# A change to a kernel

A Trainium2 kernel in Tile for eight cores. Each change is traced through the code before it is run; then its result is given, and at the end why.

## The inputs

From the reference program:

~~~python
kernel_name = 'mk_adj_resnorm_d2_adj_128_1c81bb'
~~~

The reference program's inputs, by name, type and shape, before any split over the cores:

~~~text
x: bfloat16 [2708, 128]
adj: bfloat16 [2708, 2708]
L0_gnn_msg_w: bfloat16 [128, 256]
L0_gnn_msg_b: bfloat16 [128]
L0_gnn_upd_w: bfloat16 [128, 256]
L0_gnn_upd_b: bfloat16 [128]
L0_gnn_ln_w: bfloat16 [128]
L0_gnn_ln_b: bfloat16 [128]
L1_gnn_Wq: bfloat16 [128, 128]
L1_gnn_bq: bfloat16 [128]
L1_gnn_Wk: bfloat16 [128, 128]
L1_gnn_bk: bfloat16 [128]
L1_gnn_Wv: bfloat16 [128, 128]
L1_gnn_bv: bfloat16 [128]
L1_gnn_Ws: bfloat16 [128, 128]
L1_gnn_bs: bfloat16 [128]
L1_gnn_Wb: bfloat16 [384, 1]
~~~

## The kernel

This version passes the check below. Parts that the changes do not touch are left out, as marked.

~~~python
import contextlib
import numpy as np
import ml_dtypes
import concourse.bass as bass
import concourse.tile as tile
from concourse import mybir
BF = mybir.dt.bfloat16
F32 = mybir.dt.float32
U16 = mybir.dt.uint16
I16 = mybir.dt.int16
I32 = mybir.dt.int32
U8 = mybir.dt.uint8
A = mybir.AluOpType
AX = mybir.AxisListType
ACT = mybir.ActivationFunctionType
N = 2708
D = 128
NC = 8
R = 339
P = 113
T = 3
LAST = N - R
DUP = 7 * R - LAST
COLS = NC * R
SEG = 170
NSEG = 16
K = 24
NE = 8
E = NE * 128
ECAP = 1020
LMAX = 60.0
H, C = 4, 32
def input_shard_spec():
    return {}
def kernel(tc, ins, outs):
# ... lines 36 to 49 left out
    cparts = dict(
        ident=np.eye(128, dtype=f),
        r16=(pp[:, None] % 16 == pp[None, :] % 16).astype(f),
        maskg2=np.concatenate([maskg, 256 * maskg], 1),
# ... lines 54 to 68 left out
    with contextlib.ExitStack() as es:
# ... lines 70 to 74 left out
        def small():
            return ps_s.tile([128, 512], F32, name="ps_small")
        def big():
            return ps_b.tile([128, 512], F32, name="ps_big")
        def acc():
            return ps_a.tile([128, 512], F32, name="ps_acc")
        keyb = [cpool.tile([128, N], F32, name=f"key{t}") for t in range(2)]
        key = [keyb[t % 2][0:P] for t in range(T)]
        wide = cpool.tile([128, N], F32, name="wide")
        iotae = cpool.tile([P, E], I16, name="iotae")
        pexp = cpool.tile([128, 1], F32, name="pexp")
        CH = [(0, 4 * SEG), (4 * SEG, 8 * SEG), (8 * SEG, N)]
        def key_cols(t, c0, c1):
            lo = key[t][:].bitcast(U16).rearrange("p (c two) -> p c two", two=2)[:, :, 0]
            nc.gpsimd.iota(lo[:, c0:c1], pattern=[[1, c1 - c0]], base=c0 + (DUP if c0 >= 7 * R else 0), channel_multiplier=0)
# ... lines 90 to 95 left out
        adjb = [cpool.tile([128, N], BF, name=f"adj{t}") for t in range(T)]
        adjt = [a[0:P] for a in adjb]
        cbf = cpool.tile([128, cw], BF, name="cbf")
        xall = cpool.tile([P, NC, T, D], BF, name="xall")
        xo = cpool.tile([P, T, D], BF, name="xo")
        own = cpool.tile([P, T], F32, name="own")
        wmu = cpool.tile([128, 2, 256], BF, name="wmu")
        eidx = cpool.tile([128, NE], F32, name="eidx")
        w1 = cpool.tile([128, 5, 128], BF, name="w1")
        brow = cpool.tile([128, 7, 128], BF, name="brow")
        nc.vector.memset(brow[:], 0.0)
        bcol = cpool.tile([128, 3], BF, name="bcol")
        bc = cpool.tile([P, 5, 128], BF, name="bc")
# ... lines 109 to 123 left out
        for i, n in ((0, "Wq"), (1, "Wk"), (4, "Wv"), (3, "Ws")):
            nc.sync.dma_start(out=w1[:, i], in_=ins["L1_gnn_" + n][:, :])
        for i, n in ((0, "L0_gnn_msg_b"), (1, "L0_gnn_upd_b"), (2, "L1_gnn_bq"), (5, "L1_gnn_bs"), (3, "L1_gnn_bk"), (6, "L1_gnn_bv")):
            nc.sync.dma_start(out=brow[0:1, i], in_=ins[n][:].unsqueeze(0))
# ... lines 128 to 138 left out
        trii1 = cv["trii"][:, P - 1:P]
        ident, headsel = cv["ident"], cv["headsel"]
        steps = []
        def at(when, fn, *args):
            steps.append((when, len(steps), fn, args))
        def emit():
            for _, _, fn, args in sorted(steps, key=lambda e: e[:2]):
                fn(*args)
            steps.clear()
        V, S, G, PE = nc.vector, nc.scalar, nc.gpsimd, nc.tensor
        def lnorm_stats(src, name):
            st = wk.tile([P, nc.vector.BN_STATS_DIM], F32, name=name + "_st")
            mv = wk.tile([P, nc.vector.BN_AGGR_DIM], F32, name=name + "_mv")
            rs = wk.tile([P, 1], F32, name=name + "_rs")
            nc.vector.bn_stats(out=st[:], in_=src)
            nc.vector.bn_aggr(out=mv[:], in_=st[:])
            nc.gpsimd.tensor_scalar(out=rs[:], in0=mv[:, 1:2], scalar1=1e-5, scalar2=None, op0=A.add)
            nc.gpsimd.tensor_tensor(out=rs[:], in0=rs[:], in1=pexp[0:P], op=A.pow)
            return mv, rs
        fj = cpool.tile([P, N], BF, name="fj")
        cneg = cpool.tile([128, 2], F32, name="cneg")
        nc.vector.memset(cneg[:, 1:2], -LMAX)
        x1T = cpool.tile([128, T, 128], BF, name="x1T")
        nc.vector.memset(x1T[:, :, P:128], 0.0)
        lflag = cpool.tile([H, 1], BF, name="lflag")
        M = [cpool.tile([P, E], BF, name=f"M{t}") for t in range(T)]
        MT = [cpool.tile([128, NE, P], BF, name=f"MT{t}") for t in range(T)]
        MTa = [cpool.tile([128, NE, P], BF, name=f"MTa{t}") for t in range(T)]
        idxl = [cpool.tile([128, NE * 8], U16, name=f"idxl{t}") for t in range(T)]
        aii = [cpool.tile([P, 1], F32, name=f"aii{t}") for t in range(T)]
        dia = [cpool.tile([P, P], BF, name=f"dia{t}") for t in range(T)]
        W = 3 * K + 3
        tab = [cpool.tile([P, W], BF, name=f"tab{t}") for t in range(T)]
        rid = cpool.tile([P, 1], F32, name="rid")
# ... lines 173 to 175 left out
        cand = [cpool.tile([P, NSEG * 8], F32, name=f"cand{t}") for t in range(T)]
        deg = cpool.tile([P, T], F32, name="deg")
        ncap = cpool.tile([P, T], F32, name="ncap")
        sel = [cpool.tile([128, NE, 3], BF, name=f"sel{t}") for t in range(T)]
        selb = [cpool.tile([128, NE, W], BF, name=f"selb{t}") for t in range(T)]
        top = [cpool.tile([P, K], F32, name=f"top{t}") for t in range(T)]
        def halves(a, ty):
            return a[:].bitcast(ty).rearrange("p (k two) -> p k two", two=2)
        def key_copy(t, c0, c1, eng=S):
            (S.copy if eng is S else eng.tensor_copy)(out=halves(key[t], BF)[:, c0:c1, 1], in_=adjt[t][:, c0:c1])
        def seg_max(t, s):
            V.max(out=cand[t][:, 8 * s:8 * s + 8], in_=key[t][:, s * SEG:min(N, (s + 1) * SEG)])
        cnd = [cpool.tile([P, NSEG * 8], F32, name=f"cnd{t}") for t in range(T)]
        off = [cpool.tile([P, 2], F32, name=f"off{t}") for t in range(T)]
        dist = [cpool.tile([P, E], BF, name=f"dist{t}") for t in range(2)]
        po_t, kb_t, ohk_t, prod_t, rhs_t, pi_t, pq_t = {}, {}, {}, {}, {}, {}, {}
        def edge_chain(t, w):
            val = halves(top[t], BF)[:, :, 1]
            def c_cnd():
                V.scalar_tensor_tensor(out=cnd[t][:], in0=halves(cand[t], U16)[:, :, 0], scalar=own[:, t:t + 1], in1=cand[t][:], op0=A.not_equal, op1=A.mult)
            def c_max(k):
                V.max(out=top[t][:, 8 * k:8 * k + 8], in_=cnd[t][:])
            def c_rep(k):
                V.match_replace(out=cnd[t][:], in_to_replace=top[t][:, 8 * k:8 * k + 8], in_values=cnd[t][:], imm_value=0.0)
            def c_deg():
                vj = wk.tile([P, K], F32, name="vj")
                V.tensor_scalar(out=vj[:], in0=val, scalar1=0.0, scalar2=0.0, op0=A.is_gt, op1=A.add, accum_out=deg[:, t:t + 1])
            def c_degb():
                degb = po_t[t, 0] = wk.tile([P, 1], BF, name="degb")
                V.tensor_copy(out=degb[:], in_=deg[:, t:t + 1])
            def c_pre():
                degb = po_t[t, 0]
                po = po_t[t] = small()
                PE.matmul(po[0:P, 1:2], lhsT=cv["nsum"][0:P, 0:P], rhs=degb[:], start=True, stop=True)
                PE.matmul(po[0:P, 0:1], lhsT=cv["tri"][0:P, 0:P], rhs=degb[:], start=True, stop=True)
            def c_tab():
                b8 = top[t][:].bitcast(U8).rearrange("p (k four) -> p four k", four=4)
                G.tensor_copy(out=tab[t][:, 0:2 * K].rearrange("p (b k) -> p b k", b=2), in_=b8[:, 0:2, :])
                G.tensor_copy(out=tab[t][:, 2 * K:3 * K], in_=val)
            def c_off():
                V.tensor_copy(out=off[t][:], in_=po_t[t][0:P, 0:2])
            def c_off16():
                off16 = wk.tile([P, 1], U16, name="off16")
                V.tensor_copy(out=off16[:], in_=off[t][:, 0:1])
                V.tensor_copy(out=tab[t][:, 3 * K:3 * K + 2], in_=off16[:].bitcast(U8))
            def c_dist(h):
                S.activation(out=dist[t % 2][:, h * 512:(h + 1) * 512], in_=iotae[:, h * 512:(h + 1) * 512], func=ACT.Abs, bias=off[t][:, 1:2])
            def c_m(h):
                V.tensor_scalar(out=M[t][:, h * 512:(h + 1) * 512], in0=dist[t % 2][:, h * 512:(h + 1) * 512], scalar1=deg[:, t:t + 1], scalar2=None, op0=A.is_lt)
            def c_sel(h):
                pq = big()
                for i in range(4):
                    j = 4 * h + i
                    PE.matmul(pq[:, i * W:(i + 1) * W], lhsT=M[t][:, j * 128:(j + 1) * 128], rhs=tab[t][:], start=True, stop=True)
                S.copy(out=selb[t][:, 4 * h:4 * h + 4].rearrange("p a b -> p (a b)"), in_=pq[:, 0:4 * W])
            def c_kk():
                kk = kb_t[t, 0] = wk.tile([128, NE], F32, name="kk")
                V.scalar_tensor_tensor(out=kk[:], in0=selb[t][:, :, 3 * K + 1], scalar=-256.0, in1=eidx[:], op0=A.mult, op1=A.add)
            def c_kb():
                kb = kb_t[t] = wk.tile([128, NE], BF, name="kb")
                V.tensor_tensor(out=kb[:], in0=kb_t[t, 0][:], in1=selb[t][:, :, 3 * K], op=A.subtract)
            def c_ohk():
                ohk = ohk_t[t] = wk.tile([128, NE, K], BF, name="ohk")
                V.tensor_tensor(out=ohk[:], in0=cv["iotak"].unsqueeze(1).to_broadcast([128, NE, K]),
                                in1=kb_t[t][:].unsqueeze(2).to_broadcast([128, NE, K]), op=A.is_equal)
            def c_prod():
                prod = prod_t[t] = wk.tile([128, NE, 3, K], BF, name="prod")
                V.tensor_tensor(out=prod[:], in0=selb[t][:, :, 0:3 * K].rearrange("p i (b k) -> p i b k", b=3),
                                in1=ohk_t[t][:].unsqueeze(2).to_broadcast([128, NE, 3, K]), op=A.mult)
            def c_sum():
                with nc.allow_low_precision("one nonzero term a sum"):
                    V.tensor_reduce(out=sel[t][:], in_=prod_t[t][:], axis=AX.X, op=A.add)
            def c_rhs():
                rhs2 = rhs_t[t] = wk.tile([128, 2, NE, 8], BF, name="rhs2")
                V.tensor_tensor(out=rhs2[:], in0=sel[t][:, :, 0:2].rearrange("p i b -> p b i").unsqueeze(3).to_broadcast([128, 2, NE, 8]),
                                in1=cv["maskg2"].rearrange("p (b g) -> p b g", b=2).unsqueeze(2).to_broadcast([128, 2, NE, 8]), op=A.mult)
            def c_idx():
                pi = small()
                for b in range(2):
                    PE.matmul(pi[:, 0:NE * 8], lhsT=cv["r16"], rhs=rhs_t[t][:, b].rearrange("p a b -> p (a b)"), start=(b == 0), stop=(b == 1))
                V.tensor_copy(out=idxl[t][:], in_=pi[:, 0:NE * 8])
# ... lines 257 to 281 left out
        def mt_build(t, h):
            pt = big()[:].bitcast(BF)
            for i in range(4):
                PE.transpose(pt[:, i * 114:i * 114 + P], M[t][:, (4 * h + i) * 128:(4 * h + i + 1) * 128], ident[0:P, 0:P])
            S.copy(out=MT[t][:, 4 * h:4 * h + 4], in_=pt[:, 0:4 * 114].rearrange("k (s p) -> k s p", s=4)[:, :, 0:P])
        def mta_build(t, eng, h0, h1):
            eng.tensor_tensor(out=MTa[t][:, h0:h1], in0=MT[t][:, h0:h1], in1=sel[t][:, h0:h1, 2].unsqueeze(2).to_broadcast([128, h1 - h0, P]), op=A.mult)
        def diagonal(t):
            cdj = wk.tile([P, NSEG * 8], F32, name="cdj")
            V.scalar_tensor_tensor(out=cdj[:], in0=halves(cand[t], U16)[:, :, 0], scalar=own[:, t:t + 1], in1=halves(cand[t], BF)[:, :, 1],
                                   op0=A.is_equal, op1=A.mult, accum_out=aii[t][:])
            S.mul(out=dia[t][:], in_=ident[0:P, 0:P], mul=aii[t][:])
        NG = 4 * T
        NF = NG + 3 * T
        fl = cpool.tile([P, NF + 2 * T], F32, name="fl")
        flb = cpool.tile([P, NF + 2 * T], BF, name="flb")
        fs = cpool.tile([1, 2], F32, name="fs")
        def negatives(t, i):
            n = N // 4
            V.tensor_scalar(out=fj[:, i * n:(i + 1) * n], in0=adjt[t][:, i * n:(i + 1) * n], scalar1=0.0, scalar2=0.0, op0=A.min, op1=A.add,
                            accum_out=fl[:, 4 * t + i:4 * t + i + 1])
        def row_flags(t):
            cval = halves(cand[t], BF)[:, :, 1]
            o = NG + 3 * t
            S.activation(out=fj[:, 0:NSEG], in_=cval[:, 7::8], func=ACT.Sign, accum_out=fl[:, o:o + 1])
            S.activation(out=fj[:, 0:NSEG * 8], in_=cval, func=ACT.Sign, accum_out=fl[:, o + 1:o + 2])
            S.activation(out=fl[:, o + 2:o + 3], in_=off[t][:, 1:2], func=ACT.Relu, scale=-1.0, bias=ncap[:, t:t + 1])
            S.activation(out=fl[:, NF + t:NF + t + 1], in_=aii[t][:], func=ACT.Sign)
        def edge_caps():
            G.tensor_scalar(out=ncap[:], in0=deg[:], scalar1=-2.0 * ECAP, scalar2=None, op0=A.add)
        def core_flag():
            S.copy(out=fl[:, NF + T:NF + 2 * T], in_=deg[:])
            S.activation(out=flb[:, 0:NG], in_=fl[:, 0:NG], func=ACT.Sign, scale=-1.0)
            S.copy(out=flb[:, NG:NF + 2 * T], in_=fl[:, NG:NF + 2 * T])
            pf = small()
            PE.matmul(pf[0:1, 0:NF + 2 * T], lhsT=trii1[0:P], rhs=flb[:], start=True, stop=True)
            S.activation(out=fj[0:1, 0:2 * T], in_=pf[0:1, NF:NF + 2 * T], func=ACT.Copy, scale=-1.0, accum_out=fs[:, 0:1])
            S.activation(out=fj[0:1, 0:NF], in_=pf[0:1, 0:NF], func=ACT.Copy, accum_out=fs[:, 1:2])
            S.activation(out=yo[0:1, T * D:T * D + 1], in_=fs[:, 1:2], func=ACT.Sign, bias=fs[:, 0:1])
        G0 = [cpool.tile([128, E], BF, name=f"G0_{t}") for t in range(T)]
        for t in range(T):
            nc.vector.memset(G0[t][:, ECAP:E], 0.0)
        aggT = cpool.tile([128, T, 128], BF, name="aggT")
        nc.vector.memset(aggT[:, :, P:128], 0.0)
        x1 = cpool.tile([P, T, D], BF, name="x1")
        xb = cpool.tile([P, T, D], F32, name="xb")
        dT = cpool.tile([128, COLS], BF, name="dT")
        wT = cpool.tile([128, 4, 128], BF, name="wT")
        xoT = cpool.tile([128, T, 128], BF, name="xoT")
        nc.vector.memset(xoT[:, :, P:128], 0.0)
        s_sb = cpool.tile([P, T, D], BF, name="s_sb")
        gd = cpool.tile([P, T, D], BF, name="gd")
        def weights(w):
            pw = small()[:].bitcast(BF)
            for i in range(2):
                PE.transpose(pw[:, i * 128:(i + 1) * 128], wmu[:, w, i * 128:(i + 1) * 128], ident)
            S.copy(out=wT[:, 2 * w:2 * w + 2].rearrange("p a b -> p (a b)"), in_=pw[:, 0:256])
        def own_xT():
            px = small()[:].bitcast(BF)
            for t in range(T):
                PE.transpose(px[:, t * 114:t * 114 + P], xo[:, t, :], ident[0:P, 0:P])
            S.copy(out=xoT[:, :, 0:P], in_=px[:, 0:342].rearrange("k (t p) -> k t p", t=T)[:, :, 0:P])
        def own_s():
            psx = small()
            for t in range(T):
                o = psx[:, t * D:(t + 1) * D]
                PE.matmul(o, lhsT=xoT[:, t], rhs=wT[:, 0], start=True, stop=False)
                PE.matmul(o, lhsT=cv["row0"], rhs=brow[:, 0], start=False, stop=True)
            S.copy(out=s_sb[:].rearrange("p t d -> p (t d)"), in_=psx[0:P, 0:T * D])
        def own_d_msg():
            psd = small()
            for t in range(T):
                o = psd[:, t * D:(t + 1) * D]
                PE.matmul(o, lhsT=ident[0:P, :], rhs=s_sb[:, t], start=True, stop=False)
                PE.matmul(o, lhsT=xoT[:, t], rhs=wT[:, 1], start=False, stop=True)
            S.activation(out=gd[:].rearrange("p t d -> p (t d)"), in_=psd[0:P, 0:T * D], func=ACT.Gelu)
        xt_t = {}
        def d_xT(s):
            pt = big()[:].bitcast(BF)
            xt = xt_t[s] = wk.tile([128, 2 * T, P], BF, name="xt")
            for i in range(2 * T):
                PE.transpose(pt[:, i * 114:i * 114 + P], xall[:, s + i // T, i % T, :], ident[0:P, 0:P])
            S.copy(out=xt[:], in_=pt[:, 0:6 * 114].rearrange("k (s p) -> k s p", s=2 * T)[:, :, 0:P])
        def d_rows(s, h):
            pd = big()
            PE.matmul(pd[:, 0:R], lhsT=wT[:, 1], rhs=xt_t[s][:, h * T:(h + 1) * T], start=True, stop=True)
            S.copy(out=dT[:, (s + h) * R:(s + h + 1) * R].rearrange("k (p t) -> k t p", t=T),
                   in_=pd[:, 0:R].rearrange("k (t p) -> k t p", t=T))
        def w_prep():
            G.tensor_copy(out=w1[:, 2].rearrange("k (c h) -> k c h", h=H), in_=w1[:, 4].rearrange("k (h c) -> k c h", h=H))
            G.tensor_copy(out=brow[0:1, 4].rearrange("k (c h) -> k c h", h=H), in_=brow[0:1, 6].rearrange("k (h c) -> k c h", h=H))
        def x_bias():
            for t in range(T):
                G.tensor_tensor(out=xb[:, t], in0=xo[:, t], in1=bc[:, 1], op=A.add)
        pa_t, pm_t = {}, {}
        pp_t = {}
        def l0_pre(t, h):
            pm = pp_t[t, h] = big()
            for i in range(4):
                j = 4 * h + i
                PE.matmul(pm[:, i * D:(i + 1) * D], lhsT=M[t][:, j * 128:(j + 1) * 128], rhs=s_sb[:, t], start=(i == 0), stop=False)
        def l0_msg(t, h):
            msg = pm_t[t, h] = wk.tile([128, 4, D], BF, name=f"msg{h}")
            if (t, h) not in pp_t:
                l0_pre(t, h)
            pm = pp_t[t, h]
            for i in range(4):
                j = 4 * h + i
                PE.matmul(pm[:, i * D:(i + 1) * D], lhsT=G0[t][:, j * 128:(j + 1) * 128], rhs=ident, start=False, stop=(i == 3))
            S.activation(out=msg[:].rearrange("p a b -> p (a b)"), in_=pm[:], func=ACT.Gelu)
        def l0_agg(t, h):
            if h == 0:
                pa_t[t] = acc()
            for i in range(4):
                PE.matmul(pa_t[t][:, 0:P], lhsT=pm_t[t, h][:, i], rhs=MTa[t][:, 4 * h + i], start=(h == 0 and i == 0), stop=False)
            if h == 1:
                PE.matmul(pa_t[t][:, 0:P], lhsT=gd[:, t], rhs=dia[t][:], start=False, stop=True)
                S.copy(out=aggT[:, t, 0:P], in_=pa_t[t][:, 0:P])
        h_t = [cpool.tile([P, D], F32, name=f"h{t}") for t in range(T)]
        st_t = {}
        def u_gelu(t):
            pu = small()
            o = pu[:, 0:D]
            PE.matmul(o, lhsT=xoT[:, t], rhs=wT[:, 2], start=True, stop=False)
            PE.matmul(o, lhsT=cv["row0"], rhs=brow[:, 1], start=False, stop=False)
            PE.matmul(o, lhsT=aggT[:, t], rhs=wT[:, 3], start=False, stop=True)
            S.activation(out=h_t[t][:], in_=pu[0:P, 0:D], func=ACT.Gelu)
        def u_add(t):
            V.tensor_tensor(out=h_t[t][:], in0=h_t[t][:], in1=xo[:, t], op=A.add)
        def u_stats(t, n):
            st = st_t[t, n] = wk.tile([P, V.BN_STATS_DIM], F32, name=f"st{n}")
            V.bn_stats(out=st[:], in_=h_t[t][:])
        def u_aggr(t, n):
            mv = st_t[t, n, "mv"] = wk.tile([P, V.BN_AGGR_DIM], F32, name=f"mv{n}")
            V.bn_aggr(out=mv[:], in_=st_t[t, n][:])
        def u_rstd(t, n):
            rs = st_t[t, n, "rs"] = wk.tile([P, 1], F32, name=f"rs{n}")
            (V if t == T - 1 else G).tensor_scalar(out=rs[:], in0=st_t[t, n, "mv"][:, 1:2], scalar1=1e-5, scalar2=None, op0=A.add)
            G.tensor_tensor(out=rs[:], in0=rs[:], in1=pexp[0:P], op=A.pow)
        def u_ln1a(t):
            V.scalar_tensor_tensor(out=h_t[t][:], in0=h_t[t][:], scalar=st_t[t, 0, "mv"][:, 0:1], in1=bc[:, 0], op0=A.subtract, op1=A.mult)
        def u_ln1b(t):
            V.scalar_tensor_tensor(out=h_t[t][:], in0=h_t[t][:], scalar=st_t[t, 0, "rs"][:], in1=xb[:, t], op0=A.mult, op1=A.add)
        def u_ln2(t):
            V.tensor_scalar(out=x1[:, t], in0=h_t[t][:], scalar1=st_t[t, 1, "mv"][:, 0:1], scalar2=st_t[t, 1, "rs"][:], op0=A.subtract, op1=A.mult)
        def u_out(t):
            pt = small()[:].bitcast(BF)
            PE.transpose(pt[:, 0:P], x1[:, t], ident[0:P, 0:P])
            V.tensor_copy(out=x1T[:, t, 0:P], in_=pt[:, 0:P])
        def layer0(t, m0, m1, a0, a1, g, u, r1, r2):
            at(m0, l0_msg, t, 0)
            at(m1, l0_msg, t, 1)
            at(a0, l0_agg, t, 0)
            at(a1, l0_agg, t, 1)
            at(g, u_gelu, t)
            if u is None:
                at(r1, u_rstd, t, 0)
                at(r2, u_rstd, t, 1)
                return
            for when, fn_, a in ((u, u_add, ()), (u + .3, u_stats, (0,)), (u + .65, u_aggr, (0,)), (r1, u_rstd, (0,)), (u + .75, u_ln1a, ()),
                                 (r1 + .8, u_ln1b, ()), (r1 + 1.2, u_stats, (1,)), (r1 + 1.5, u_aggr, (1,)), (r2, u_rstd, (1,)), (r2 + .8, u_ln2, ()), (r2 + 1.2, u_out, ())):
                at(when, fn_, t, *a)
        xg = cpool.tile([128, T, NC, P], BF, name="xg")
        q = cpool.tile([P, T, D], BF, name="q")
        kvo = cpool.tile([P, T, 2 * D], BF, name="kvo")
        lii = cpool.tile([P, T, H], F32, name="lii")
        pvd = cpool.tile([P, T, D + H], BF, name="pvd")
        zb = cpool.tile([P, T], F32, name="zb")
        xrh = cpool.tile([P, T, D], F32, name="xrh")
        xs = cpool.tile([P, T, D], F32, name="xs")
        wa = cpool.tile([P, D], F32, name="wa")
        wb = cpool.tile([P, D], F32, name="wb")
        bcf = cpool.tile([128, 2], F32, name="bcf")
        kv = cpool.tile([128, COLS], F32, name="kv")
        kvb = kv[:].bitcast(BF).rearrange("k (s p t two) -> k s p t two", s=NC, t=T, two=2)
        yo = cpool.tile([P, T * D + 1], BF, name="yo")
        V.memset(yo[:, T * D:T * D + 1], 0.0)
        G1 = [cpool.tile([128, E], F32, name=f"G1_{t}") for t in range(T)]
        for t in range(T):
            nc.vector.memset(G1[t][:, ECAP:E], 0.0)
        nb = cpool.tile([128, 4], BF, name="nb")
        nn = cpool.tile([H, 4], F32, name="nn")
        ex = cpool.tile([H, 4], F32, name="ex")
        V.memset(ex[:, 0:2], 0.125)
        V.memset(ex[:, 2:4], 0.5)
        lab = [cpool.tile([128, D], F32, name=f"lab{i}") for i in range(2)]
        labb = [cpool.tile([128, D], BF, name=f"labb{i}") for i in range(2)]
        lna = cpool.tile([128, 2], F32, name="lna")
        def lb_gram():
            pw = small()
            for i in range(2):
                PE.matmul(pw[:, i * D:(i + 1) * D], lhsT=w1[:, i], rhs=w1[:, i], start=True, stop=True)
            for i in range(2):
                S.copy(out=lab[i][:], in_=pw[:, i * D:(i + 1) * D])
        def lb_mask():
            blk = headsel.unsqueeze(2).to_broadcast([128, H, C])
            for i in range(2):
                G.tensor_tensor(out=labb[i][:].rearrange("p (h c) -> p h c", h=H), in0=lab[i][:].rearrange("p (h c) -> p h c", h=H), in1=blk, op=A.mult)
                b = bcol[:, 2 - 2 * i:3 - 2 * i]
                G.tensor_tensor(out=nb[:, 2 + i:3 + i], in0=b, in1=b, op=A.mult)
        def lb_square():
            pw = small()
            for i in range(2):
                PE.matmul(pw[:, i * D:(i + 1) * D], lhsT=labb[i][:], rhs=labb[i][:], start=True, stop=True)
            for i in range(2):
                S.activation(out=lab[i][:], in_=pw[:, i * D:(i + 1) * D], func=ACT.Square, accum_out=lna[:, i:i + 1])
            S.copy(out=nb[:, 0:2], in_=lna[:])
        def lb_norm():
            pw = small()
            PE.matmul(pw[0:H, 0:4], lhsT=headsel, rhs=nb[:], start=True, stop=True)
            S.copy(out=nn[:], in_=pw[0:H, 0:4])
        def lb_bound():
            G.tensor_tensor(out=nn[:], in0=nn[:], in1=ex[:], op=A.pow)
            G.tensor_scalar(out=nn[:, 0:2], in0=nn[:, 0:2], scalar1=float(np.sqrt(D)), scalar2=None, op0=A.mult)
            G.tensor_tensor(out=nn[:, 0:2], in0=nn[:, 0:2], in1=nn[:, 2:4], op=A.add)
            G.tensor_tensor(out=nn[:, 0:1], in0=nn[:, 0:1], in1=nn[:, 1:2], op=A.mult)
        def lb_flag():
            S.activation(out=nn[:, 1:2], in_=nn[:, 0:1], func=ACT.Relu, bias=cneg[0:H, 1:2], scale=float(1.1 / np.sqrt(C)))
            S.activation(out=lflag[:], in_=nn[:, 1:2], func=ACT.Sign)
        ff = cpool.tile([1, 2], F32, name="ff")
        fi = cpool.tile([1, 1], I32, name="fi")
        def flag_count():
            pf = small()
            PE.matmul(pf[0:1, 0:NC], lhsT=trii1[0:P], rhs=yg12[:, :, 2 * D], start=True, stop=True)
            PE.matmul(pf[0:1, NC:NC + 1], lhsT=trii1[0:H], rhs=lflag[:], start=True, stop=True)
            S.activation(out=fj[0:1, 0:NC + 1], in_=pf[0:1, 0:NC + 1], func=ACT.Copy, accum_out=ff[:, 0:1])
            G.tensor_copy(out=fi[:], in_=ff[:, 0:1])
        def dense_path():
            sp = cpool
            blk = sp.tile([128, C, H], F32, name="sl_blk")
            nc.vector.tensor_copy(out=blk[:], in_=headsel.unsqueeze(1).to_broadcast([128, C, H]))
            mean = sp.tile([128, 128], F32, name="sl_mean")
            nc.vector.memset(mean[:], 1.0 / D)
            cols = sp.tile([128, 8], BF, name="sl_cols")
            for i, n in enumerate(["L0_gnn_msg_b", "L0_gnn_upd_b", "L0_gnn_ln_w", "L0_gnn_ln_b", "L1_gnn_bq", "L1_gnn_bk", "L1_gnn_bv", "L1_gnn_bs"]):
                nc.sync.dma_start(out=cols[:, i:i + 1], in_=ins[n][:].unsqueeze(1))
            wbc = sp.tile([128, 3], BF, name="sl_wbc")
            nc.sync.dma_start(out=wbc[:], in_=ins["L1_gnn_Wb"][:, :].rearrange("(a k) o -> k (a o)", a=3))
            cf = sp.tile([128, 8], F32, name="sl_cf")
            nc.vector.tensor_copy(out=cf[:], in_=cols[:])
            gw = sp.tile([128, 2], F32, name="sl_gw")
            nc.vector.tensor_tensor(out=gw[:, 0:1], in0=wbc[:, 0:1], in1=wbc[:, 2:3], op=A.add)
            nc.vector.tensor_tensor(out=gw[:, 1:2], in0=wbc[:, 1:2], in1=wbc[:, 2:3], op=A.subtract)
            x1t, ab, dn = adjb
            kT, vT = keyb[0][:].bitcast(BF)[:, 0:N], keyb[0][:].bitcast(BF)[:, N:2 * N]
            big_a, big_b = keyb[1], wide
            xc = sp.tile([128, 1], BF, name="sl_xc")
            cs = sp.tile([128, 16], F32, name="sl_cs")
            cb = sp.tile([128, 2], BF, name="sl_cb")
            qb = sp.tile([128, 128], BF, name="sl_qb")
            V = nc.vector
            nc.vector.tensor_copy(out=dn[:, 0:7 * R], in_=dT[:, 0:7 * R])
            nc.vector.tensor_copy(out=dn[:, 7 * R:N], in_=dT[:, 7 * R + DUP:COLS])
            def col_norm(dst, src, tmp):
                pn = small()
                nc.tensor.matmul(pn[:, 0:1], lhsT=mean[:], rhs=src, start=True, stop=True)
                V.tensor_tensor(out=tmp[:, 0:1], in0=src, in1=pn[:, 0:1], op=A.subtract)
                V.tensor_tensor(out=tmp[:, 1:2], in0=tmp[:, 0:1], in1=tmp[:, 0:1], op=A.mult)
                nc.tensor.matmul(pn[:, 1:2], lhsT=mean[:], rhs=tmp[:, 1:2], start=True, stop=True)
                V.tensor_scalar(out=tmp[:, 1:2], in0=pn[:, 1:2], scalar1=1e-5, scalar2=None, op0=A.add)
                nc.gpsimd.tensor_tensor(out=tmp[:, 1:2], in0=tmp[:, 1:2], in1=pexp[:], op=A.pow)
                V.tensor_tensor(out=dst, in0=tmp[:, 0:1], in1=tmp[:, 1:2], op=A.mult)
            with tc.For_i(0, N, 1) as i:
                nc.sync.dma_start(out=ab[:], in_=adj[bass.ds(i, 1), :].rearrange("o c -> (o c)").partition_broadcast(128))
                nc.sync.dma_start(out=xc[:], in_=x[bass.ds(i, 1), :].rearrange("o c -> c o"))
                pu = small()
                nc.tensor.matmul(pu[:, 0:1], lhsT=wT[:, 0], rhs=xc[:], start=True, stop=True)
                V.tensor_tensor(out=cs[:, 0:1], in0=pu[:, 0:1], in1=cf[:, 0:1], op=A.add)
                nc.scalar.activation(out=big_a[:], in_=dn[:], func=ACT.Gelu, bias=cs[:, 0:1])
                V.scalar_tensor_tensor(out=big_b[:], in0=big_a[:], scalar=1.0, in1=ab[:], op0=A.mult, op1=A.mult, accum_out=cs[:, 1:2])
                V.tensor_copy(out=cb[:, 0:1], in_=cs[:, 1:2])
                nc.tensor.matmul(pu[:, 1:2], lhsT=wT[:, 2], rhs=xc[:], start=True, stop=False)
                nc.tensor.matmul(pu[:, 1:2], lhsT=wT[:, 3], rhs=cb[:, 0:1], start=False, stop=True)
                nc.scalar.activation(out=cs[:, 2:3], in_=pu[:, 1:2], func=ACT.Gelu, bias=cf[:, 1:2])
                V.tensor_tensor(out=cs[:, 2:3], in0=cs[:, 2:3], in1=xc[:], op=A.add)
                col_norm(cs[:, 3:4], cs[:, 2:3], cs[:, 4:6])
                V.tensor_scalar(out=cs[:, 3:4], in0=cs[:, 3:4], scalar1=cf[:, 2:3], scalar2=cf[:, 3:4], op0=A.mult, op1=A.add)
                V.tensor_tensor(out=cs[:, 3:4], in0=cs[:, 3:4], in1=xc[:], op=A.add)
                col_norm(x1t[:, bass.ds(i, 1)], cs[:, 3:4], cs[:, 4:6])
            for c0 in range(0, N, 512):
                c1 = min(N, c0 + 512)
                for j, (dst, w) in enumerate(((kT, w1[:, 1]), (vT, w1[:, 2]))):
                    pk = big()
                    nc.tensor.matmul(pk[:, 0:c1 - c0], lhsT=w, rhs=x1t[:, c0:c1], start=True, stop=True)
                    V.tensor_scalar(out=dst[:, c0:c1], in0=pk[:, 0:c1 - c0], scalar1=bcf[:, j:j + 1], scalar2=None, op0=A.add)
            with tc.For_i(0, N, 1) as i:
                nc.sync.dma_start(out=ab[:], in_=adj[bass.ds(i, 1), :].rearrange("o c -> (o c)").partition_broadcast(128))
                V.tensor_copy(out=xc[:], in_=x1t[:, bass.ds(i, 1)])
                pu = small()
                nc.tensor.matmul(pu[:, 0:1], lhsT=w1[:, 0], rhs=xc[:], start=True, stop=True)
                nc.tensor.matmul(pu[:, 1:2], lhsT=w1[:, 3], rhs=xc[:], start=True, stop=True)
                V.tensor_scalar(out=cs[:, 0:1], in0=pu[:, 0:1], scalar1=cf[:, 4:5], scalar2=float(1.0 / np.sqrt(np.float32(C))), op0=A.add, op1=A.mult)
                V.tensor_tensor(out=cs[:, 1:2], in0=pu[:, 1:2], in1=cf[:, 7:8], op=A.add)
                V.tensor_scalar(out=qb[:], in0=blk[:].rearrange("p c h -> p (c h)"), scalar1=cs[:, 0:1], scalar2=None, op0=A.mult)
                V.tensor_scalar(out=big_b[:], in0=ab[:], scalar1=0.0, scalar2=-1e30, op0=A.is_equal, op1=A.mult)
                for c0 in range(0, N, 512):
                    c1 = min(N, c0 + 512)
                    pk = big()
                    nc.tensor.matmul(pk[:, 0:c1 - c0], lhsT=qb[:], rhs=kT[:, c0:c1], start=True, stop=True)
                    V.tensor_tensor(out=big_a[:, c0:c1], in0=pk[:, 0:c1 - c0], in1=big_b[:, c0:c1], op=A.add)
                V.tensor_reduce(out=cs[:, 2:3], in_=big_a[:], axis=AX.X, op=A.max)
                V.tensor_scalar(out=big_a[:], in0=big_a[:], scalar1=cs[:, 2:3], scalar2=None, op0=A.subtract)
                nc.scalar.activation(out=big_a[:], in_=big_a[:], func=ACT.Exp)
                V.scalar_tensor_tensor(out=big_b[:], in0=ab[:], scalar=0.0, in1=big_a[:], op0=A.not_equal, op1=A.mult, accum_out=cs[:, 3:4])
                V.scalar_tensor_tensor(out=big_a[:], in0=big_b[:], scalar=1.0, in1=vT[:], op0=A.mult, op1=A.mult, accum_out=cs[:, 4:5])
                V.tensor_scalar(out=cs[:, 3:4], in0=cs[:, 3:4], scalar1=1e-30, scalar2=None, op0=A.max)
                V.reciprocal(out=cs[:, 3:4], in_=cs[:, 3:4])
                V.tensor_tensor(out=cs[:, 4:5], in0=cs[:, 4:5], in1=cs[:, 3:4], op=A.mult)
                V.tensor_tensor(out=cs[:, 5:6], in0=cs[:, 4:5], in1=gw[:, 0:1], op=A.mult)
                V.scalar_tensor_tensor(out=cs[:, 5:6], in0=cs[:, 1:2], scalar=gw[:, 1:2], in1=cs[:, 5:6], op0=A.mult, op1=A.add)
                nc.tensor.matmul(pu[:, 2:3], lhsT=mean[:], rhs=cs[:, 5:6], start=True, stop=True)
                nc.scalar.activation(out=cs[:, 7:8], in_=pu[:, 2:3], func=ACT.Tanh, scale=0.5 * D)
                V.tensor_scalar(out=cs[:, 7:8], in0=cs[:, 7:8], scalar1=0.5, scalar2=0.5, op0=A.mult, op1=A.add)
                V.tensor_tensor(out=cs[:, 8:9], in0=cs[:, 1:2], in1=cs[:, 4:5], op=A.subtract)
                V.tensor_scalar(out=cs[:, 8:9], in0=cs[:, 8:9], scalar1=cs[:, 7:8], scalar2=cs[:, 4:5], op0=A.mult, op1=A.add)
                V.tensor_tensor(out=cs[:, 8:9], in0=cs[:, 8:9], in1=xc[:], op=A.add)
                col_norm(cb[:, 1:2], cs[:, 8:9], cs[:, 9:11])
                nc.sync.dma_start(out=out[bass.ds(i, 1), :].rearrange("o c -> c o"), in_=cb[:, 1:2])
        def own_proj(t):
            pq = small()
            PE.matmul(pq[:], lhsT=cv["row0"], rhs=brow[:, 2:6], start=True, stop=False)
            PE.matmul(pq[:], lhsT=x1T[:, t], rhs=w1[:, 0:4], start=False, stop=True)
            S.mul(out=q[:, t], in_=pq[0:P, 0:D], mul=float(1.0 / np.sqrt(np.float32(C))))
            S.copy(out=kvo[:, t], in_=pq[0:P, D:3 * D])
            S.mul(out=xrh[:, t], in_=pq[0:P, 3 * D:4 * D], mul=0.5)
        def own_xs(t, eng):
            eng.tensor_tensor(out=xs[:, t], in0=xrh[:, t], in1=x1[:, t], op=A.add)
        pd_t = [cpool.tile([P, 1], F32, name=f"pd{t}") for t in range(T)]
        def own_mask(t):
            G.tensor_scalar(out=pd_t[t][:], in0=aii[t][:], scalar1=0.0, scalar2=-1e4, op0=A.is_equal, op1=A.mult)
        def own_logit(t):
            lj = wk.tile([P, D], F32, name="lj")
            V.tensor_tensor(out=lj[:], in0=q[:, t], in1=kvo[:, t, 0:D], op=A.mult)
            V.tensor_reduce(out=lii[:, t], in_=lj[:].rearrange("p (h c) -> p h c", h=H), axis=AX.X, op=A.add)
        def own_exp(t):
            S.activation(out=pvd[:, t, D:D + H], in_=lii[:, t], func=ACT.Exp, bias=pd_t[t][:])
        def own_pv(t):
            V.tensor_tensor(out=pvd[:, t, 0:D].rearrange("p (c h) -> p c h", h=H), in0=kvo[:, t, D:2 * D].rearrange("p (c h) -> p c h", h=H),
                            in1=pvd[:, t, D:D + H].unsqueeze(1).to_broadcast([P, C, H]), op=A.mult)
            zj = wk.tile([P, D], F32, name="zj")
            V.scalar_tensor_tensor(out=zj[:], in0=xrh[:, t], scalar=1.0, in1=wb[:], op0=A.mult, op1=A.mult, accum_out=zb[:, t:t + 1])
        def kv_table(t, h, split):
            s = slice(h * 4, (h + 1) * 4)
            for j, w in enumerate((w1[:, 1], w1[:, 2])):
                pk = acc() if t == T - 1 and h and j else big()
                PE.matmul(pk[:, 0:452], lhsT=w, rhs=xg[:, t, s], start=True, stop=True)
                o, i = kvb[:, s, :, t, j], pk[:, 0:452].rearrange("k (s p) -> k s p", s=4)
                if split and j:
                    V.tensor_scalar(out=o, in0=i, scalar1=bcf[:, j:j + 1], scalar2=None, op0=A.add)
                else:
                    S.activation(out=o, in_=i, func=ACT.Identity, bias=bcf[:, j:j + 1])
        def layer1_gather(t):
            G.indirect_copy(G1[t][:, 0:ECAP], kv[:], idxl[t][:], True)
        qe = [cpool.tile([128, E], BF, name=f"qe{t}") for t in range(T)]
        pr_t = [cpool.tile([128, E], BF, name=f"pr{t}") for t in range(2)]
        pvp_t = [cpool.tile([128, NE, D + H], BF, name=f"pvp{t}") for t in range(2)]
        pv_t, pl_t, o_t = {}, {}, {}
        den_t = [cpool.tile([P, H], F32, name=f"den{t}") for t in range(T)]
        ot_t = [cpool.tile([P, D], F32, name=f"ot{t}") for t in range(T)]
        df_t = [cpool.tile([P, D], F32, name=f"df{t}") for t in range(T)]
        o2_t = [cpool.tile([P, D], F32, name=f"o2{t}") for t in range(T)]
        z_t = cpool.tile([P, T], F32, name="z_t")
        def a_q(t, h):
            pq = big()
            PE.matmul(pq[:], lhsT=q[:, t], rhs=M[t][:, h * 512:(h + 1) * 512], start=True, stop=True)
            S.copy(out=qe[t][:, h * 512:(h + 1) * 512], in_=pq[:])
        def gcol(t):
            return G1[t][:].bitcast(BF).rearrange("p (c two) -> p c two", two=2)
        def a_prod(t, h):
            r = slice(h * 512, (h + 1) * 512)
            V.tensor_tensor(out=pr_t[t % 2][:, r], in0=qe[t][:, r], in1=gcol(t)[:, r, 0], op=A.mult)
        def a_v(t, h):
            pv = pv_t[t, h] = big()[:].bitcast(BF)
            for i in range(4):
                PE.transpose(pv[:, i * D:(i + 1) * D], gcol(t)[:, (4 * h + i) * 128:(4 * h + i + 1) * 128, 1], ident)
        def a_logit(t, h):
            pl = small()
            for i in range(4):
                j = 4 * h + i
                PE.matmul(pl[:, i * H:(i + 1) * H], lhsT=pr_t[t % 2][:, j * 128:(j + 1) * 128], rhs=headsel, start=True, stop=True)
            S.activation(out=pvp_t[t % 2][:, 4 * h:4 * h + 4, D:D + H], in_=pl[:, 0:4 * H].rearrange("p (a b) -> p a b", b=H), func=ACT.Exp)
        def a_pv(t, h):
            g = slice(4 * h, 4 * h + 4)
            pvp = pvp_t[t % 2]
            V.tensor_tensor(out=pvp[:, g, 0:D].rearrange("p a (c h) -> p a c h", h=H), in0=pv_t[t, h][:, 0:4 * D].rearrange("p (a c h) -> p a c h", a=4, h=H),
                            in1=pvp[:, g, D:D + H].unsqueeze(2).to_broadcast([128, 4, C, H]), op=A.mult)
        def a_own(t):
            po = o_t[t] = acc()
            PE.matmul(po[0:P, 0:D + H], lhsT=ident[0:P, 0:P], rhs=pvd[:, t], start=True, stop=False)
        def a_out(t, h):
            for i in range(4):
                j = 4 * h + i
                PE.matmul(o_t[t][0:P, 0:D + H], lhsT=MT[t][:, j], rhs=pvp_t[t % 2][:, j], start=False, stop=(j == NE - 1))
        def a_den(t):
            V.tensor_scalar(out=den_t[t][:], in0=o_t[t][0:P, D:D + H], scalar1=1e-30, scalar2=2.0, op0=A.max, op1=A.mult)
        def a_rec(t):
            V.reciprocal(out=den_t[t][:], in_=den_t[t][:])
        def a_div(t):
            V.tensor_tensor(out=ot_t[t][:].rearrange("p (c h) -> p c h", h=H), in0=o_t[t][0:P, 0:D].rearrange("p (c h) -> p c h", h=H),
                            in1=den_t[t][:].unsqueeze(1).to_broadcast([P, C, H]), op=A.mult)
        def a_gate(t):
            zj = wk.tile([P, D], F32, name="zj")
            V.scalar_tensor_tensor(out=zj[:], in0=ot_t[t][:], scalar=1.0, in1=wa[:], op0=A.mult, op1=A.mult, accum_out=z_t[:, t:t + 1])
            S.activation(out=z_t[:, t:t + 1], in_=z_t[:, t:t + 1], func=ACT.Tanh, bias=zb[:, t:t + 1])
        def a_diff(t, eng):
            eng.tensor_tensor(out=df_t[t][:], in0=xrh[:, t], in1=ot_t[t][:], op=A.subtract)
        def a_sum(t, eng):
            eng.tensor_tensor(out=o2_t[t][:], in0=xs[:, t], in1=ot_t[t][:], op=A.add)
        def a_mix(t):
            V.scalar_tensor_tensor(out=df_t[t][:], in0=df_t[t][:], scalar=z_t[:, t:t + 1], in1=o2_t[t][:], op0=A.mult, op1=A.add)
        def a_stats(t):
            st = st_t[t, 2] = wk.tile([P, V.BN_STATS_DIM], F32, name="st2")
            V.bn_stats(out=st[:], in_=df_t[t][:])
        def a_ln(t):
            (V if t == T - 1 else G).tensor_scalar(out=yo[:, t * D:(t + 1) * D], in0=df_t[t][:], scalar1=st_t[t, 2, "mv"][:, 0:1], scalar2=st_t[t, 2, "rs"][:], op0=A.subtract, op1=A.mult)
        def gates():
            G.tensor_tensor(out=wa[:], in0=bc[:, 2], in1=bc[:, 4], op=A.add)
            G.tensor_tensor(out=wb[:], in0=bc[:, 3], in1=bc[:, 4], op=A.subtract)
            G.tensor_copy(out=bcf[:], in_=bcol[:, 0:2])
        z = 54.2
        e = z + 11.75
        dum = cpool.tile([1, 1], F32, name="dum")
        V.memset(dum[:], 0.0)
        at(11.0, lambda: S.activation(out=dum[:], in_=dum[:], func=ACT.Gelu))
        at(12.0, weights, 0)
        at(12.3, weights, 1)
        for i, w in enumerate((12.7, 13.3, 14.0)):
            at(w, key_copy, 0, *CH[i])
        at(15.6, key_copy, 1, 0, 8 * SEG, S)
        at(17.5, key_copy, 1, 8 * SEG, N, G)
        at(20.5, key_copy, 2, 0, 8 * SEG, G)
        at(22.1, key_copy, 2, 8 * SEG, N, G)
        for s in range(NSEG):
            at(13.5 + .25 * s, seg_max, 0, s)
            at(17.7 + .5 * s, seg_max, 1, s)
            at(26.3 + .32 * s, seg_max, 2, s)
        edge_chain(0, (17.6, 21.3, 24.0))
        edge_chain(1, (25.9, 29.4, 32.2))
        edge_chain(2, (32.0, 34.8, 37.2))
        for w, fn_, a in ((16.8, d_xT, (0,)), (17.4, d_xT, (2,)), (18.0, d_rows, (0, 0)), (18.3, d_rows, (0, 1)), (18.7, d_xT, (4,)),
                          (19.3, d_rows, (2, 0)), (19.6, d_rows, (2, 1)), (20.0, d_xT, (6,)), (22.3, d_rows, (4, 0)), (23.3, d_rows, (4, 1)),
                          (23.7, d_rows, (6, 0)), (24.0, d_rows, (6, 1)), (24.6, own_xT, ()), (25.3, own_s, ()), (26.9, own_d_msg, ()),
                          (23.7, w_prep, ()), (24.5, x_bias, ()), (25.7, gates, ()),
                          (31.0, lb_gram, ()), (33.8, lb_mask, ()), (42.0, lb_square, ()), (45.6, lb_norm, ()), (51.2, lb_bound, ()), (z + 9.5, lb_flag, ())):
            at(w, fn_, *a)
        at(32.0, diagonal, 0)
        at(28.3, mt_build, 0, 0)
        at(28.5, mt_build, 0, 1)
        at(31.6, mta_build, 0, G, 0, NE)
        layer0(0, 32.7, 33.6, 34.3, 35.1, 35.8, None, 39.0, 44.4)
        for w, fn_, a in ((36.3, u_add, (0,)), (36.4, u_stats, (0, 0)), (36.5, u_aggr, (0, 0)), (36.9, u_ln1a, (0,)),
                          (40.2, u_ln1b, (0,)), (40.4, u_stats, (0, 1)), (40.6, u_aggr, (0, 1)), (45.1, u_ln2, (0,)), (46.7, u_out, (0,))):
            at(w, fn_, *a)
        at(40.3, diagonal, 1)
        at(33.6, mt_build, 1, 0)
        at(33.7, mt_build, 1, 1)
        at(39.75, mta_build, 1, V, 0, 4)
        at(39.8, mta_build, 1, V, 4, NE)
        layer0(1, 39.8, 40.0, 41.0, 41.3, 41.8, None, 44.5, 46.15)
        for w, fn_, a in ((42.8, u_add, (1,)), (43.0, u_stats, (1, 0)), (43.2, u_aggr, (1, 0)), (43.3, u_ln1a, (1,)),
                          (45.6, u_ln1b, (1,)), (45.7, u_stats, (1, 1)), (46.1, u_aggr, (1, 1)), (47.55, u_ln2, (1,)), (47.6, u_out, (1,))):
            at(w, fn_, *a)
        at(40.7, diagonal, 2)
        at(41.9, l0_pre, 2, 0)
        at(42.1, l0_pre, 2, 1)
        at(38.5, mt_build, 2, 0)
        at(38.6, mt_build, 2, 1)
        at(40.9, mta_build, 2, V, 0, 4)
        at(41.0, mta_build, 2, V, 4, NE)
        layer0(2, 44.4, 44.8, 45.8, 46.5, 47.1, 47.2, 47.9, 49.45)
        for i, w in enumerate((41.1, 41.15, 41.2, 46.2, 48.4, 49.5, 50.9, 50.92, 50.94, 50.96, z + 2.5, z + 2.55)):
            at(w, negatives, i // 4, i % 4)
        yg0 = cpool.tile([P, NC, D], BF, name="yg0")
        yg12 = cpool.tile([P, NC, 2 * D + 1], BF, name="yg12")
        with tc.manual_schedule(), contextlib.ExitStack() as ces:
            cc = None
            def open_cc(*shared):
                nonlocal cc
                ces.close()
                cc = ces.enter_context(tc.collective(replica_groups=[list(range(NC))], shared_outs=list(shared), sems=T))
            def send(t):
                cc.remote_dma_broadcast_einops(xg[:, t], x1T[:, t, 0:P], remote_sem=cc.sems[t], repeat="R k p -> S k R p")
            def recv(t):
                cc.wait_inc(cc.sems[t], 16, acquire=[xg[:, t]])
            def dest(t):
                return yg12[:, :, (t - 1) * D:t * D + (t == T - 1)] if t else yg0[:]
            def send_out(t):
                cc.remote_dma_broadcast_einops(dest(t), yo[:, t * D:(t + 1) * D + (t == T - 1)], remote_sem=cc.sems[t], repeat="R p c -> S p R c")
            def store(*ts):
                for t in ts:
                    cc.wait_inc(cc.sems[t], 16, acquire=[dest(t)])
                y, t0, n = (yg12 if ts[0] else yg0), ts[0], len(ts)
                nc.sync.dma_start(out=out[0:7 * R, :].rearrange("(s p t) c -> p s t c", s=7, t=T)[:, :, t0:t0 + n], in_=y[:, 0:7, 0:n * D].rearrange("p s (t c) -> p s t c", c=D))
                last = out[LAST:N, :].rearrange("(p t) c -> p t c", t=T)
                p0 = [-(-(DUP - t) // T) for t in ts]
                for i, t in enumerate(ts):
                    if p0[i] < max(p0):
                        nc.sync.dma_start(out=last[p0[i]:max(p0), t], in_=y[p0[i]:max(p0), 7, i * D:(i + 1) * D])
                nc.sync.dma_start(out=last[max(p0):P, t0:t0 + n], in_=y[max(p0):P, 7, 0:n * D].rearrange("p (t c) -> p t c", c=D))
            at(45.6, open_cc, xg[:])
            at(46.8, send, 0)
            at(47.85, send, 1)
            at(51.1, send, 2)
            at(47.88, recv, 0)
            at(48.7, recv, 1)
            at(52.5, recv, 2)
            for h in range(2):
                at(47.9 + .1 * h, kv_table, 0, h, False)
                at((48.8, 50.7)[h], kv_table, 1, h, False)
                at(52.6 + .1 * h, kv_table, 2, h, True)
            at(51.0, own_proj, 0)
            at(51.05, own_proj, 1)
            at(z + .3, own_proj, 2)
            at(47.4, lambda: S.activation(out=dum[:], in_=dum[:], func=ACT.Exp))
            for t in range(T):
                at(46.3, own_mask, t)
                at(z + (.15, 1.0, 2.2)[t], own_xs, t, V)
                at((52.0, z + .1, z + 1.3)[t], own_logit, t)
                at(z + (.05, .8, 1.8)[t], own_exp, t)
                at(z + (.2, 1.1, 2.3)[t], own_pv, t)
                at(z + 3.9 * t - .2, layer1_gather, t)
                for h in range(2):
                    at(z + (.1, 1.2, 2.)[t] + .1 * h, a_q, t, h)
                at(z + (3.2, 5.6, 9.4)[t], row_flags, t)
            at(46.4, edge_caps)
            at(e + 1.9, core_flag)
            at(e - .1, lambda: open_cc(yg0[:], yg12[:]))
            for w, fn_, t, *a in (
                    (z + 4.1, a_prod, 0, 0), (z + 4.1, a_v, 0, 0), (z + 4.7, a_prod, 0, 1), (z + 4.7, a_logit, 0, 0), (z + 4.75, a_v, 0, 1), (z + 5.3, a_logit, 0, 1),
                    (z + 5.4, a_own, 0), (z + 6.0, a_pv, 0, 0), (z + 6.2, a_out, 0, 0), (z + 6.4, a_pv, 0, 1), (z + 6.6, a_out, 0, 1), (z + 7.6, a_den, 0), (z + 7.7, a_rec, 0),
                    (z + 7.75, a_div, 0), (z + 7.8, a_gate, 0),
                    (z + 7.9, a_v, 1, 0), (z + 7.95, a_prod, 1, 0), (z + 8.0, a_logit, 1, 0), (z + 8.05, a_v, 1, 1), (z + 8.5, a_prod, 1, 1), (z + 8.6, a_logit, 1, 1),
                    (z + 9.1, a_own, 1), (z + 9.1, a_pv, 1, 0), (z + 9.2, a_out, 1, 0), (z + 9.3, a_diff, 0, V), (z + 9.4, a_sum, 0, V),
                    (z + 9.5, a_pv, 1, 1), (z + 9.6, a_out, 1, 1), (z + 9.9, a_mix, 0), (z + 10.2, a_stats, 0), (z + 10.5, u_aggr, 0, 2), (z + 10.55, a_den, 1), (z + 10.7, a_rec, 1),
                    (z + 10.8, a_div, 1), (z + 11.0, a_gate, 1), (e + .15, a_diff, 1, G), (e + .2, a_sum, 1, G),
                    (e, a_v, 2, 0), (e, a_prod, 2, 0), (e + .1, u_rstd, 0, 2), (e + .4, a_logit, 2, 0), (e + .45, a_v, 2, 1), (e + 1.35, a_mix, 1), (e + .6, a_prod, 2, 1), (e + 1.1, a_logit, 2, 1),
                    (e + 2.0, a_stats, 1), (e + 1.25, a_own, 2), (e + 2.1, u_aggr, 1, 2), (e + 1.3, a_pv, 2, 0), (e + 1.4, a_out, 2, 0), (e + 2.15, u_rstd, 1, 2), (e + 1.45, a_ln, 0),
                    (e + 1.65, a_pv, 2, 1), (e + 1.7, a_out, 2, 1), (e + 1.9, send_out, 0), (e + 2.2, a_ln, 1), (e + 2.4, send_out, 1),
                    (e + 2.9, a_den, 2), (e + 3.0, a_rec, 2), (e + 3.1, a_div, 2), (e + 3.3, a_gate, 2),
                    (e + 3.5, a_diff, 2, V), (e + 3.7, a_sum, 2, V), (e + 4.1, a_mix, 2), (e + 4.5, a_stats, 2), (e + 4.8, u_aggr, 2, 2), (e + 5.0, u_rstd, 2, 2), (e + 5.8, a_ln, 2), (e + 6.0, send_out, 2)):
                at(w, fn_, t, *a)
            at(e + 4.5, store, 0)
            at(e + 7.5, store, 1, 2)
            at(e + 8., flag_count)
            emit()
        fv = nc.values_load(fi[0:1, 0:1], min_val=0, max_val=NC + H)
        with tc.If(fv > 0):
            dense_path()
~~~

## The check

Each version is built for the chip and then run in the instruction-level simulator with its race detector on. The run must end, and the outputs must be finite and agree with the reference within bounds. A version can fail by a data race, a semaphore race, a deadlock, NaN or inf, wrong values, a read of memory that it has not written, or a refusal by the build. The simulator fills memory that was never written with NaN and refuses most reads of bytes that still belong to an earlier tile. Tile gives a tile its slot at its first write; tiles of one tag take their slots in the order in which the code first writes them, while other ready work may be reordered; a deadlock over slots is found when the kernel is built.

## Change 1, to the kernel above

~~~diff
--- before.py
+++ after.py
@@ -620,10 +620,16 @@
                             in1=pvd[:, t, D:D + H].unsqueeze(1).to_broadcast([P, C, H]), op=A.mult)
             zj = wk.tile([P, D], F32, name="zj")
             V.scalar_tensor_tensor(out=zj[:], in0=xrh[:, t], scalar=1.0, in1=wb[:], op0=A.mult, op1=A.mult, accum_out=zb[:, t:t + 1])
+        def warm(n):
+            pw = acc()
+            for i in range(n):
+                PE.matmul(pw[:], lhsT=ident, rhs=w1[:, 0:4], start=True, stop=True)
         def kv_table(t, h, split):
             s = slice(h * 4, (h + 1) * 4)
             for j, w in enumerate((w1[:, 1], w1[:, 2])):
                 pk = acc() if t == T - 1 and h and j else big()
+                if (0, 0) < (t, h) < (T - 1, 0):
+                    warm(1)
                 PE.matmul(pk[:, 0:452], lhsT=w, rhs=xg[:, t, s], start=True, stop=True)
                 o, i = kvb[:, s, :, t, j], pk[:, 0:452].rearrange("k (s p) -> k s p", s=4)
                 if split and j:
@@ -790,7 +796,10 @@
                 at((48.8, 50.7)[h], kv_table, 1, h, False)
                 at(52.6 + .1 * h, kv_table, 2, h, True)
             at(51.0, own_proj, 0)
-            at(51.05, own_proj, 1)
+            at(47.2, warm, 6)
+            at(47.65, warm, 2)
+            at(51.1, warm, 3)
+            at(z + .15, own_proj, 1)
             at(z + .3, own_proj, 2)
             at(47.4, lambda: S.activation(out=dum[:], in_=dum[:], func=ACT.Exp))
             for t in range(T):
~~~

### Trace

1. The diff, hunk by hunk.
   - New `warm(n)`: one `acc()` tile (tag `ps_acc`, [128,512] F32), then n matmuls with `lhsT=ident`, `rhs=w1[:, 0:4]`.
   - `kv_table`: calls `warm(1)` between choosing `pk` and its matmul, for `(0, 0) < (t, h) < (T - 1, 0)`.
   - Schedule: `warm` at 47.2 (6), 47.65 (2) and 51.1 (3). `own_proj(1)` moves from 51.05 to `z + .15`.

2. Operands of `warm`. `ident` is [128,128] BF in `cbf`; `w1[:, 0:4]` is 4 × 128 = 512 BF columns. The output is 512 fp32 = 2048 bytes, one bank, and the Trainium skill's PSUM rules cap one matmul output at exactly that. `own_proj` already uses the same moving operand into a full `pq[:]`. This is legal.

3. Are all four slices of `w1` written by 47.2? Slices 0, 1 and 3 come from the DMAs of `Wq`, `Wk` and `Ws`. Slice 2 comes from `G.tensor_copy(out=w1[:, 2]...` in `w_prep` at 23.7, fed by slice 4 (`Wv`). So every slice has an earlier writer.

4. Does an unread `ps_acc` tile block a slot? The pool depth is in omitted lines, so take one slot as the hardest case.
   - `l0_agg(2, 0)` at 45.8 takes `pa_t[2]`; `l0_agg(2, 1)` at 46.5 ends with the `S.copy` into `aggT`. `warm(6)` at 47.2 comes after that last reader.
   - The tiles at 47.65 and inside `kv_table` have only PE matmuls as accessors, so they are released when those matmuls end.
   - `kv_table(2, 1)` with j=1 takes `acc()` at 52.7, after `warm(3)` at 51.1; its reader is in the same call. `a_own(0)` follows at 59.6.
   No lifetime encloses a `warm` call, so no slot cycle arises even at depth one.

5. The `kv_table` condition by hand: (0,0) false; (0,1), (1,0), (1,1) true; (2,0) and (2,1) false. Each true call runs `warm(1)` for j=0 and j=1, six in all. Could `warm` clear the bits of `pk`? `pk` there is a `big()` tile in another bank, and its own matmul has `start=True`. Repeated writes to `pw` stay on TensorE, whose matmuls complete in program order by the skill's account. No accumulation group is disturbed.

6. The moved `own_proj(1)`. It writes `q[:, 1]`, `kvo[:, 1]` and `xrh[:, 1]` through `S.mul(out=q[:, t]...`, `S.copy(out=kvo[:, t]...` and a second `S.mul`. With z = 54.2 the new time is 54.35. Its readers for t=1:
   - `own_logit`: `(52.0, z + .1, z + 1.3)[t]` gives 54.3.
   - `own_exp` 55.0, `own_xs` 55.2, `own_pv` 55.3, `a_q` 55.4 and 55.5.
   The later five follow 54.35. Does `own_logit(1)` follow it?

7. `emit` runs `sorted(steps, key=lambda e: e[:2])`, so `when` decides and sequence number only breaks ties. 54.3 is below 54.35: `own_logit(1)` is issued first. Rounding near 1e-14 cannot bridge 0.05. Before the change, 51.05 preceded 54.3.

8. What does that call read? `V.tensor_tensor(out=lj[:], in0=q[:, t], in1=kvo[:, t, 0:D], op=A.mult)` with t=1. `q` and `kvo` are `cpool` tiles. The printed code gives them no memset; the only writer of these regions is `own_proj`, per t. `own_proj(0)` at 51.0 filled only index 0. Tile takes dependencies from accesses already traced, so this read has no producer to wait for; the later `S` writes merely become write-after-read behind it. The bytes of index 1 are unwritten when VectorE reads them.

9. Consequences: the fill is NaN, so `lj`, then `lii[:, 1]`, then `pvd[:, 1, D:D + H]` through `Exp` would be NaN, entering `a_own(1)` and the output. `own_logit(1)` is not repeated. `own_proj(0)` and `own_logit(0)` keep 51.0 before 52.0; t=2 keeps 54.5 before 55.5.

10. Weighing: the `warm` matmuls close on slots, operands and bits. The early read in step 8 is certain on every schedule, as it follows from emission order. It is met as a read of never-written bytes; NaN is its sequel, so E is the nearest alternative label. The version is forecast to fail by that read.

Verdict before the run: it reads memory that it has not written, or goes out of bounds (chance of passing: 3 in 100).

### Result

The version read memory that it had not written, or went out of bounds.

~~~text
concourse.bass_interp.WorkerFailure: Worker process crashed during simulation: 1 (exit code 1), 2 (exit code 1), 4 (exit code 1), 5 (exit code 1), 6 (exit code 1), 7 (exit code 1), 8 (exit code 1)
Worker 1 raised RuntimeError: Attempt to read data for sbuf tensor q_247 (id: 90) accessed memory that's uninitialized
(The other workers' errors are in this exception's `raised`, and on stderr.)
~~~

## Trying a fix

Steps 7 and 8 found this fault. The message's `q_247` is the tile `q`: `own_logit(1)`, at z + .1 = 54.3, reads `q[:, 1]` before `own_proj(1)`, moved to z + .15 = 54.35, writes it. The repair must place the logit after the projection; moving the logit keeps the new projection time.

~~~diff
--- before.py
+++ after.py
@@ -806,5 +806,5 @@
                 at(46.3, own_mask, t)
                 at(z + (.15, 1.0, 2.2)[t], own_xs, t, V)
-                at((52.0, z + .1, z + 1.3)[t], own_logit, t)
+                at((52.0, z + .2, z + 1.3)[t], own_logit, t)
                 at(z + (.05, .8, 1.8)[t], own_exp, t)
                 at(z + (.2, 1.1, 2.3)[t], own_pv, t)
~~~

At z + .2 = 54.4 the logit follows the projection at 54.35, so `q[:, 1]` and `kvo[:, 1]` have traced writers, and it still precedes `own_exp(1)` at 55.0. The `lj` tiles stay in order 0, 1, 2, and no tile or byte is added. The remaining risk is a fault of the `warm` matmuls that the crash hid, perhaps in the left-out pool depths; their operands and slots trace clean, so a pass is likely. Chance of passing: 93 in 100.

The patched version passed the check.

The run confirms that placing `own_logit(1)` after `own_proj(1)` ends the uninitialized read; the patched version was not run on a chip. It shows no fault from the `warm` calls in the simulator. The patch cures the fault and keeps every line of the change. What it gives up is the old place of one logit: `own_xs(0)` at z + .15 and `own_pv(0)` at z + .2 now precede it on VectorE.

## Why change 1 failed

The deciding rule is Tile's, which takes dependencies from the accesses traced so far, so in straight code Tile by itself makes a read wait only for a write already traced. The sort key of `emit` sets that order. Before the change, 51.05 came before 54.3 and protected the read.

A chip would be harmed (not run): `own_logit(1)` would form `lii[:, 1]` from whatever bytes lay in `q[:, 1]` and `kvo[:, 1]`. It is never repeated, so `own_exp` and `own_pv` would carry wrong values into `a_own(1)`.

The trace in hindsight. The forecast was right. Step 6 has two slips that do not touch the verdict: its list of readers counts `own_exp(1)`, which reads `lii` and `pd_t` and so depends on the projection only through `own_logit(1)`, and it leaves out `a_diff(1)`, which reads `xrh[:, 1]` at `e + .15` = 66.1, also after 54.35. Steps 7 and 8 decided it. Recounted, the times of steps 6 and 9 hold for the failing version, and so do the six `warm(1)` runs of step 5. The result confirms the early read as the first stop. Step 9's NaN sequel was not run, because the simulator stopped at the read. Step 4 assumed one `ps_acc` slot because the pool line is left out. A deadlock over slots is found when the kernel is built, and the failing version had been built before its run stopped, so the crash could not have hidden such a fault, as the text of the try supposed.

To carry over. When a step's time in a sorted emission list is moved, compare the new time with that of every reader of each region it writes, since a reader emitted earlier gets no dependency on it. For a step moved earlier, compare it likewise with the writers of what it reads.
